# A change to a kernel

A Trainium2 kernel in raw Bass for eight cores. Each change is traced through the code before it is run; then its result is given, and at the end why.

## The inputs

From the reference program:

~~~python
kernel_name = 'mk_dlrm_tower_d1_rec_r8_3e640b'
~~~

The reference program's inputs, by name, type and shape, before any split over the cores:

~~~text
dense_ctx: float32 [2048, 16]
ids: int32 [2048, 32]
tbl_0: float32 [1250, 64]
tbl_1: float32 [1250, 64]
tbl_2: float32 [1000, 64]
tbl_3: float32 [12500, 64]
tbl_4: float32 [125000, 64]
tbl_5: float32 [1250, 64]
tbl_6: float32 [1000, 64]
tbl_7: float32 [1250, 64]
tbl_8: float32 [1250, 64]
tbl_9: float32 [125000, 64]
tbl_10: float32 [1000, 64]
tbl_11: float32 [12500, 64]
tbl_12: float32 [1000, 64]
tbl_13: float32 [1000, 64]
tbl_14: float32 [125000, 64]
tbl_15: float32 [1000, 64]
tbl_16: float32 [1000, 64]
tbl_17: float32 [12500, 64]
tbl_18: float32 [1250, 64]
tbl_19: float32 [1000, 64]
tbl_20: float32 [12500, 64]
tbl_21: float32 [1000, 64]
tbl_22: float32 [1250, 64]
tbl_23: float32 [1000, 64]
tbl_24: float32 [1000, 64]
tbl_25: float32 [1000, 64]
tbl_26: float32 [1250, 64]
tbl_27: float32 [1250, 64]
tbl_28: float32 [12500, 64]
tbl_29: float32 [12500, 64]
tbl_30: float32 [1000, 64]
tbl_31: float32 [1000, 64]
W_top1: float32 [512, 512]
b_top1: float32 [512]
W_top2: float32 [512, 256]
b_top2: float32 [256]
W_top3: float32 [256, 1]
L0_rec_kernel: float32 [64, 496, 64]
~~~

## The kernel

This version passes the check below.

~~~python
from contextlib import ExitStack
import numpy as np
import concourse.bass as bass
from concourse import mybir
F32 = mybir.dt.float32
I32 = mybir.dt.int32
U32 = mybir.dt.uint32
ALU = mybir.AluOpType
ACT = mybir.ActivationFunctionType
CORES = 8
BATCH, FIELDS, DIM, DENSE = 2048, 32, 64, 16
H1, H2 = 512, 256
N = BATCH // CORES
SUBS = N // 128
PAIRS = FIELDS * (FIELDS - 1) // 2
PHASES = FIELDS // 2
Z_BLOCKS = (PAIRS + DENSE) // 128
H1_BLOCKS, H2_BLOCKS = H1 // 128, H2 // 128
T_SLOTS = 3
PROD_SLOTS = 8
Z_BANK_PHASES = (1, 3, 5)
LOOKUP_FIELDS = {0: (2, 6), 2: (10, 12), 4: (13, 15), 6: (16, 19)}
LOOKUP_PHASES = list(LOOKUP_FIELDS)
LOOKUP_CHUNKS = 8
ORDER = [f for f in range(FIELDS) if all(f not in pair for pair in LOOKUP_FIELDS.values())]
for phase, pair in LOOKUP_FIELDS.items():
    ORDER[2 * phase:2 * phase] = pair
def pair_row(r, c):
    r, c = sorted((ORDER[r], ORDER[c]))
    return r * (FIELDS - 1) - r * (r - 1) // 2 + c - r - 1
def units_in_order():
    units = []
    for m in range(1, PHASES):
        left = list(range(m))
        if len(units) % 2:
            units.append((m, left.pop(min(1, m - 1))))
        if len(left) % 2:
            left = left[1:] + left[:1] if left[0] == 0 else left
        units += [(m, k) for k in left]
    return units
UNITS = units_in_order()
TAILS = PHASES // 2
K_COLS = len(UNITS) * 2 * DIM
def unit_col(m, k):
    return (m * (m - 1) // 2 + k) * 2 * DIM
def tail_col(t):
    return K_COLS + t * DIM
def plan():
    items = [(b[0], (a, b), None) for a, b in zip(UNITS[::2], UNITS[1::2])]
    half = max(i for i, item in enumerate(items) if item[0] <= PHASES // 2 - 1) + 1
    items.insert(half, (PHASES // 2 - 1, None, 0))
    items.append((PHASES - 1, None, 1))
    z_rows = [None] * (Z_BLOCKS * 128)
    for i, (_, units, group) in enumerate(items):
        bank, place = divmod(i // 2, 16)
        for q in range(4):
            row = 128 * (2 * bank + i % 2) + 32 * q + 2 * place
            if units is None:
                t = 4 * group + q
                z_rows[row] = pair_row(4 * t, 4 * t + 1)
                z_rows[row + 1] = pair_row(4 * t + 2, 4 * t + 3)
            else:
                m, k = units[q % 2]
                c = 2 * m + q // 2
                z_rows[row] = pair_row(2 * k, c)
                z_rows[row + 1] = pair_row(2 * k + 1, c)
    for j in range(2):
        for q in range(4):
            for e in range(2):
                z_rows[128 * (2 + j) + 32 * q + 30 + e] = PAIRS + 8 * j + 2 * q + e
    assert sorted(z_rows) == list(range(PAIRS + DENSE))
    return items, z_rows
HALVES = (slice(0, 64), slice(64, 128))
ITEM_LIST, Z_ROWS = plan()
ITEMS = len(ITEM_LIST)
FIRST_ITEM = [min(i for i, x in enumerate(ITEM_LIST) if x[0] >= m) for m in range(PHASES)]
POOL_ITEMS = [50, 54, 58]
def one_hots_before(item):
    chunks = [(n, j) for n in (2, 3) for j in range(LOOKUP_CHUNKS)]
    return chunks[4:][2 * item - 2:2 * item] if item else chunks[:4]
def transposed_before(p):
    return max(0, FIRST_ITEM[p] - (0 if p < 5 else 1 if p < 8 else 2))
def transpose_before(item):
    return [p for p in range(1, PHASES) if transposed_before(p) == item]
def gather_after(p, field):
    last = transposed_before(p) - 8
    return last if field else (last + transposed_before(p - 1) - 8) // 2
def by_vector(i):
    return i + 1 - sum(j <= i for j in POOL_ITEMS)
def wait_multiplied(engine, i, vector_sem, pool_sem):
    if i in POOL_ITEMS:
        engine.wait_ge(pool_sem, POOL_ITEMS.index(i) + 1)
    else:
        engine.wait_ge(vector_sem, by_vector(i))
def dlrm_tower(nc, ids, lookup_ids, lookup_rows, tables, lookup_tables, k_phases, k_tails, w1, b1, w2, b2, w3, dense,
               sel_in, ident_in, y_out):
    ctx = ExitStack()
    with ctx:
        def sb(name, shape, dt=F32):
            return ctx.enter_context(nc.sbuf_tensor(name, shape, dt))
        def psum(name, shape):
            return ctx.enter_context(nc.psum_tensor(name, shape, F32))
        def sem(name):
            return ctx.enter_context(nc.semaphore(name))
        k_sb = sb("k_sb", [128, K_COLS + TAILS * DIM])
        idx = sb("idx", [128, PHASES * 2 * SUBS], I32)
        wanted = sb("wanted", [128, len(LOOKUP_PHASES), 2, N], I32)
        row_of = sb("row_of", [128, LOOKUP_CHUNKS])
        stage = sb("stage", [128, PHASES, SUBS, 2, DIM])
        looked_in = sb("looked_in", [128, len(LOOKUP_PHASES), 2, LOOKUP_CHUNKS, DIM])
        e_t = sb("e_t", [128, PHASES, N])
        e_tail = sb("e_tail", [128, TAILS, N])
        prod = sb("prod", [128, PROD_SLOTS // 2, 4, 2, N])
        one_hot = [prod[:, 2 * n:2 * n + 2].rearrange("p a q j n -> p (a q j) n").rearrange(
            "p (c f) n -> p c f n", f=2) for n in range(2)]
        one_hot += [k_sb[:, unit_col(m, 0):unit_col(m, 0) + LOOKUP_CHUNKS * 2 * N].rearrange(
            "p (c f n) -> p c f n", c=LOOKUP_CHUNKS, f=2) for m in (13, 10)]
        t_sb = sb("t_sb", [128, 4, N])
        w1_sb = sb("w1_sb", [128, Z_BLOCKS, H1])
        w2_sb = sb("w2_sb", [128, H1_BLOCKS, H2])
        w3_sb = sb("w3_sb", [128, H2_BLOCKS])
        b1_sb = sb("b1_sb", [128, H1_BLOCKS])
        b2_sb = sb("b2_sb", [128, H2_BLOCKS])
        z_sb = sb("z_sb", [128, Z_BLOCKS, N])
        dense_sb = sb("dense_sb", [128, 2, N])
        h1_sb = sb("h1_sb", [128, H1_BLOCKS, N])
        h2_sb = sb("h2_sb", [128, H2_BLOCKS, N])
        y_sb = sb("y_sb", [1, N])
        sel = sb("sel", [128, 62])
        ident = sb("ident", [128, 128])
        t_ps = psum("t_ps", [128, T_SLOTS, 4, N])
        z_ps = psum("z_ps", [128, 2, N])
        e_ps = psum("e_ps", [128, 2, N])
        ident_loaded = sem("ident_loaded")
        sel_loaded = sem("sel_loaded")
        idx_loaded = sem("idx_loaded")
        rows_loaded = sem("rows_loaded")
        wanted_loaded = [sem(f"wanted_loaded{p}") for p in LOOKUP_PHASES]
        lookups_loaded = [sem(f"lookups_loaded{p}") for p in LOOKUP_PHASES]
        one_hot_ready = sem("one_hot_ready")
        k_loaded = [sem(f"k_loaded{m}") for m in range(PHASES)]
        dense_zeroed = sem("dense_zeroed")
        dense_loaded = sem("dense_loaded")
        mlp_weights_loaded = sem("mlp_weights_loaded")
        gathered = [sem(f"gathered{p}") for p in range(PHASES)]
        transposed = sem("transposed")
        e_t_ready = sem("e_t_ready")
        e_tail_ready = sem("e_tail_ready")
        items_formed = sem("items_formed")
        items_multiplied = sem("items_multiplied")
        items_copied = sem("items_copied")
        pool_multiplied = sem("pool_multiplied")
        items_summed = sem("items_summed")
        z_stored = sem("z_stored")
        h1_formed = sem("h1_formed")
        h1_stored = sem("h1_stored")
        h2_formed = sem("h2_formed")
        h2_stored = sem("h2_stored")
        y_formed = sem("y_formed")
        y_stored = sem("y_stored")
        y_written = sem("y_written")
        def e_out(p):
            return (z_ps if p in Z_BANK_PHASES else e_ps)[:, 0, :]
        def h1_out(n):
            return t_ps[:, 2, n, :]
        def prod_slot(i):
            return prod[:, i // 2 % (PROD_SLOTS // 2), :, i % 2, :]
        def by_pairs(chunks):
            return chunks.rearrange("p (a b) n -> p a b n", b=2)
        def rows_of(i):
            _, units, group = ITEM_LIST[i]
            if units is None:
                return by_pairs(e_tail[:, 4 * group:4 * group + 4, :])
            first, second = units[0][1], units[1][1]
            return e_t[:, first:second + 1:second - first, :].unsqueeze(1).to_broadcast([128, 2, 2, N])
        block = ctx.enter_context(nc.Block())
        @block.gpsimd
        def _(pool):
            nc.gpsimd.memset(dense_sb[:], 0.0).then_inc(dense_zeroed, 1)
            pool.wait_ge(idx_loaded, 16)
            for p in range(PHASES):
                if p in LOOKUP_PHASES:
                    continue
                for field in range(2):
                    if p >= 8:
                        pool.wait_ge(items_formed, gather_after(p, field))
                    elif p >= 5:
                        pool.wait_ge(e_t_ready, p - 3 + field)
                    for sub in range(SUBS):
                        column = (p * 2 + field) * SUBS + sub
                        pool.indirect_dma_start(
                            stage[:, p, sub, field, :], None, tables[2 * p + field],
                            bass.IndirectOffsetOnAxis(
                                ap=idx[:, column:column + 1].bitcast(U32), axis=0),
                        ).then_inc(gathered[p], 16)
            for n, i in enumerate(POOL_ITEMS):
                pool.wait_ge(items_summed, i // 2 * 2 - PROD_SLOTS + 2)
                pool.wait_ge(items_copied, n + 1)
                nc.gpsimd.tensor_tensor(
                    by_pairs(prod_slot(i)), by_pairs(t_sb[:]), rows_of(i), ALU.mult
                ).then_inc(pool_multiplied, 1)
        @block.sync
        def _(sp):
            def load_k(m):
                sp.dma_start(k_sb[:, unit_col(m, 0):unit_col(m, m)], k_phases[m]
                             ).then_inc(k_loaded[m], 16)
            def load_lookup(n):
                sp.dma_start(wanted[:, n], lookup_ids[:, n]).then_inc(wanted_loaded[n], 16)
                sp.dma_start(looked_in[:, n], lookup_tables[n]).then_inc(lookups_loaded[n], 16)
            sp.dma_start(idx[:], ids).then_inc(idx_loaded, 16)
            sp.dma_start(row_of[:], lookup_rows).then_inc(rows_loaded, 16)
            load_lookup(0)
            sp.wait_ge(lookups_loaded[0], 16)
            sp.dma_start(ident[:], ident_in).then_inc(ident_loaded, 16)
            load_lookup(1)
            load_k(1)
            sp.wait_ge(lookups_loaded[1], 16)
            load_k(2)
            load_k(3)
            load_lookup(2)
            load_k(4)
            sp.dma_start(sel[:], sel_in).then_inc(sel_loaded, 16)
            sp.wait_ge(lookups_loaded[2], 16)
            load_lookup(3)
            for m in range(5, 7):
                load_k(m)
            sp.wait_ge(dense_zeroed, 1)
            for q in range(4):
                sp.dma_start(dense_sb[32 * q + 30:32 * q + 32], dense[q]).then_inc(dense_loaded, 16)
            for m in range(7, PHASES):
                sp.wait_ge(e_t_ready, m - 3)
                load_k(m)
                if m == 7:
                    sp.dma_start(k_sb[:, K_COLS:], k_tails).then_inc(k_loaded[0], 16)
            for to, source in ((w1_sb, w1), (w2_sb, w2), (w3_sb, w3), (b1_sb, b1), (b2_sb, b2)):
                sp.dma_start(to[:], source).then_inc(mlp_weights_loaded, 16)
        @block.tensor
        def _(pe):
            def transpose_phase(p):
                before = p - 2 if p in Z_BANK_PHASES else p - 1 if p - 1 not in Z_BANK_PHASES else p - 2
                if before >= 0:
                    pe.wait_ge(e_tail_ready, before + 1)
                if p in LOOKUP_PHASES:
                    look_up(p)
                    return
                pe.wait_ge(gathered[p], 2 * SUBS * 16)
                for sub in range(SUBS):
                    last = nc.tensor.transpose(e_out(p)[:, sub * 128:(sub + 1) * 128],
                                               stage[:, p, sub].rearrange("p f d -> p (f d)"), ident[:])
                last.then_inc(transposed, 1)
            def look_up(p):
                n = LOOKUP_PHASES.index(p)
                pe.wait_ge(lookups_loaded[n], 16)
                for j in range(LOOKUP_CHUNKS):
                    pe.wait_ge(one_hot_ready, n * LOOKUP_CHUNKS + j + 1)
                    for field, here in enumerate(HALVES):
                        last = nc.tensor.matmul(e_out(p)[here], looked_in[:, n, field, j],
                                                one_hot[n][:, j, field],
                                                start=j == 0, stop=j == LOOKUP_CHUNKS - 1)
                last.then_inc(transposed, 1)
            def form(i):
                phase, units, group = ITEM_LIST[i]
                slot = i % T_SLOTS
                pe.wait_ge(e_t_ready, phase + 1)
                if i >= T_SLOTS:
                    wait_multiplied(pe, i - T_SLOTS, items_multiplied, items_copied)
                if units is None:
                    pe.wait_ge(k_loaded[0], 16)
                    for q in range(4):
                        t = 4 * group + q
                        col = tail_col(t)
                        for odd, here in enumerate(HALVES):
                            rows, m = HALVES[1 - odd], 2 * t + odd
                            last = nc.tensor.matmul(t_ps[here, slot, q, :], k_sb[rows, col:col + DIM],
                                                    e_t[rows, m, :], start=q % 2 == 0, stop=q % 2 == 1)
                else:
                    for m in sorted({m for m, _ in units}):
                        pe.wait_ge(k_loaded[m], 16)
                    for b, (m, k) in enumerate(units):
                        col = unit_col(m, k)
                        for a, rows in enumerate(HALVES):
                            last = nc.tensor.matmul(t_ps[:, slot, 2 * a + b, :],
                                                    k_sb[rows, col:col + 2 * DIM], e_t[rows, m, :],
                                                    start=b == 0, stop=b == 1)
                last.then_inc(items_formed, 1)
            def sum_two(i):
                if i == 0:
                    pe.wait_ge(sel_loaded, 16)
                    pe.wait_ge(e_tail_ready, Z_BANK_PHASES[-1] + 1)
                if i == 32:
                    pe.wait_ge(z_stored, 2)
                bank, place = divmod(i // 2, 16)
                selector = sel[:, 30 - 2 * place:62 - 2 * place]
                two = prod[:, i // 2 % (PROD_SLOTS // 2)]
                for j in range(2):
                    wait_multiplied(pe, i + j, items_multiplied, pool_multiplied)
                for q in range(4):
                    last = nc.tensor.matmul(z_ps[32 * q:32 * q + 32], selector, two[:, q],
                                            start=place == 0, stop=place == 15 or i == ITEMS - 2)
                last.then_inc(items_summed, 2)
            def h1_step(n, b, starts):
                return nc.tensor.matmul(h1_out(n), w1_sb[:, b, n * 128:(n + 1) * 128], z_sb[:, b, :],
                                        start=starts and b == 0 and n % 2 == 0,
                                        stop=b == Z_BLOCKS - 1 and n % 2 == 1)
            def h1_first_half(banks):
                for n in banks:
                    for b in range(Z_BLOCKS // 2):
                        h1_step(n, b, True)
            def mlp_end():
                for b in range(Z_BLOCKS // 2, Z_BLOCKS):
                    pe.wait_ge(z_stored, b + 1)
                    for n in range(H1_BLOCKS):
                        last = h1_step(n, b, False)
                        if b == Z_BLOCKS - 1 and n % 2:
                            last.then_inc(h1_formed, 2)
                for b in range(H1_BLOCKS):
                    pe.wait_ge(h1_stored, b + 1)
                    for j in range(H2_BLOCKS):
                        last = nc.tensor.matmul(t_ps[:, 0, 2 * j, :], w2_sb[:, b, j * 128:(j + 1) * 128],
                                                h1_sb[:, b, :], start=b == 0, stop=b == H1_BLOCKS - 1)
                        if b == H1_BLOCKS - 1:
                            last.then_inc(h2_formed, 1)
                for j in range(H2_BLOCKS):
                    pe.wait_ge(h2_stored, j + 1)
                    last = nc.tensor.matmul(t_ps[0:1, 1, 0, :], w3_sb[:, j:j + 1], h2_sb[:, j, :],
                                            start=j == 0, stop=j == H2_BLOCKS - 1)
                last.then_inc(y_formed, 1)
            look_up(0)
            pe.wait_ge(ident_loaded, 16)
            for i in range(ITEMS):
                for p in transpose_before(i):
                    transpose_phase(p)
                form(i)
                if i % 4 == 3 and i > 3:
                    sum_two(i - 7)
                    sum_two(i - 5)
            sum_two(ITEMS - 6)
            sum_two(ITEMS - 4)
            pe.wait_ge(mlp_weights_loaded, 5 * 16)
            pe.wait_ge(items_multiplied, by_vector(ITEMS - 3))
            h1_first_half((0, 1))
            sum_two(ITEMS - 2)
            h1_first_half((2, 3))
            mlp_end()
        @block.vector
        def _(dve):
            def multiply(i):
                if i >= PROD_SLOTS:
                    dve.wait_ge(items_summed, i // 2 * 2 - PROD_SLOTS + 2)
                if ITEM_LIST[i][1] is None:
                    dve.wait_ge(e_tail_ready, ITEM_LIST[i][0] + 1)
                else:
                    dve.wait_ge(e_t_ready, ITEM_LIST[i][0] + 1)
                dve.wait_ge(items_formed, i + 1)
                nc.vector.tensor_tensor(
                    by_pairs(prod_slot(i)), by_pairs(t_ps[:, i % T_SLOTS]), rows_of(i), ALU.mult
                ).then_inc(items_multiplied, 1)
            def one_hot_chunk(n, j):
                for field in range(2):
                    last = nc.vector.tensor_scalar(one_hot[n][:, j, field], wanted[:, n, field],
                                                   row_of[:, j:j + 1], None, ALU.is_equal)
                last.then_inc(one_hot_ready, 1)
            dve.wait_ge(rows_loaded, 16)
            for n in range(2):
                dve.wait_ge(wanted_loaded[n], 16)
                for j in range(LOOKUP_CHUNKS):
                    one_hot_chunk(n, j)
            for i in range(ITEMS):
                for n, j in one_hots_before(i):
                    if j == 0:
                        dve.wait_ge(wanted_loaded[n], 16)
                    one_hot_chunk(n, j)
                if i not in POOL_ITEMS:
                    multiply(i)
            dve.wait_ge(dense_loaded, 4 * 16)
            dve.wait_ge(items_summed, ITEMS)
            for j in range(2):
                nc.vector.tensor_tensor(z_sb[:, 2 + j, :], z_ps[:, j, :], dense_sb[:, j, :], ALU.add
                                        ).then_inc(z_stored, 1)
        @block.scalar
        def _(act):
            def copy_phase(p):
                act.wait_ge(transposed, p + 1)
                nc.scalar.copy(e_t[:, p, :], e_out(p)).then_inc(e_t_ready, 1)
                here = HALVES[p % 2]
                nc.scalar.copy(e_tail[here, p // 2, :], e_out(p)[here]).then_inc(e_tail_ready, 1)
            def copy_item(i):
                n = POOL_ITEMS.index(i)
                act.wait_ge(items_formed, i + 1)
                if n > 0:
                    act.wait_ge(pool_multiplied, n)
                nc.scalar.copy(t_sb[:], t_ps[:, i % T_SLOTS]).then_inc(items_copied, 1)
            def store_first_bank():
                act.wait_ge(items_summed, 32)
                for j in range(2):
                    nc.scalar.copy(z_sb[:, j, :], z_ps[:, j]).then_inc(z_stored, 1)
            def relu(to, source, bias):
                return nc.scalar.activation(to, source, ACT.Relu, bias=bias)
            act.wait_ge(rows_loaded, 16)
            nc.scalar.copy(y_sb[:, 0:1], row_of[0:1, 0:1])
            copy_phase(0)
            for i in range(ITEMS):
                for p in transpose_before(i):
                    copy_phase(p)
                if i in POOL_ITEMS:
                    copy_item(i)
                if i == 36:
                    store_first_bank()
            for n in range(H1_BLOCKS):
                act.wait_ge(h1_formed, n + 1)
                relu(h1_sb[:, n, :], h1_out(n), b1_sb[:, n:n + 1]
                     ).then_inc(h1_stored, 1)
            for j in range(H2_BLOCKS):
                act.wait_ge(h2_formed, j + 1)
                relu(h2_sb[:, j, :], t_ps[:, 0, 2 * j, :], b2_sb[:, j:j + 1]).then_inc(h2_stored, 1)
            act.wait_ge(y_formed, 1)
            nc.scalar.copy(y_sb[:], t_ps[0:1, 1, 0, :]).then_inc(y_stored, 1)
            act.wait_ge(y_stored, 1)
            act.dma_start(y_out, y_sb[:]).then_inc(y_written, 16)
            act.wait_ge(y_written, 16)
def kernel(**inputs):
    from concourse.bass_utils import run_bass_kernel_spmd
    nc = bass.Bass("TRN2", target_bir_lowering=False)
    repeated, per_core = {}, {}
    def declare(name, shape, dtype):
        return nc.dram_tensor(name, shape, mybir.dt.from_np(dtype), kind="ExternalInput").ap()
    def give(name, array):
        repeated[name] = np.ascontiguousarray(array)
        return declare(name, array.shape, array.dtype)
    def give_split(name, array):
        per_core[name] = np.ascontiguousarray(array)
        return declare(name, array.shape[1:], array.dtype)
    ordered = np.asarray(inputs["ids"])[:, ORDER]
    ids = ordered.reshape(CORES, SUBS, 128, FIELDS)
    ids = give_split("ids_in", ids.transpose(0, 2, 3, 1).reshape(CORES, 128, FIELDS * SUBS))
    wanted = ordered[:, [2 * p + field for p in LOOKUP_PHASES for field in range(2)]]
    wanted = wanted.reshape(CORES, 1, N, len(LOOKUP_PHASES), 2).transpose(0, 1, 3, 4, 2)
    wanted = give_split("lookup_ids_in", np.repeat(wanted, 128, axis=1))
    rows = np.arange(128 * LOOKUP_CHUNKS, dtype=np.float32).reshape(128, LOOKUP_CHUNKS)
    rows = give("lookup_rows_in", rows)
    dense = np.asarray(inputs["dense_ctx"]).reshape(CORES, N, 2, 4, 2)
    dense = give_split("dense_in", dense.transpose(0, 3, 4, 2, 1))
    looked_up = [f for pair in LOOKUP_FIELDS.values() for f in pair]
    tables = [None if f in looked_up else give(f"table_{f}", np.asarray(inputs[f"tbl_{f}"])) for f in ORDER]
    lookup_tables = []
    for p, pair in LOOKUP_FIELDS.items():
        both = np.zeros((128, 2, LOOKUP_CHUNKS, DIM), np.float32)
        for field, f in enumerate(pair):
            table = np.asarray(inputs[f"tbl_{f}"]).reshape(-1, LOOKUP_CHUNKS, DIM)
            both[:len(table), field] = table
        lookup_tables.append(give(f"lookup_table_{p}", both))
    k = np.asarray(inputs["L0_rec_kernel"])
    def weights(r, c):
        pair = k[:, pair_row(r, c), :]
        return pair if ORDER[r] < ORDER[c] else pair.T
    k_phases = [None]
    for m in range(1, PHASES):
        halves = [np.concatenate([weights(r, c) for r in range(2 * m)], axis=1) for c in (2 * m, 2 * m + 1)]
        k_phases.append(give(f"k{m}_in", np.concatenate(halves)))
    k_tails = give("k_tails_in", np.concatenate(
        [np.concatenate([weights(4 * t + 3, 4 * t + 2) for t in range(TAILS)], axis=1),
         np.concatenate([weights(4 * t, 4 * t + 1) for t in range(TAILS)], axis=1)]))
    w1 = give("w1_in", np.asarray(inputs["W_top1"])[Z_ROWS].reshape(Z_BLOCKS, 128, H1).transpose(1, 0, 2))
    b1 = give("b1_in", np.asarray(inputs["b_top1"]).reshape(H1_BLOCKS, 128).T)
    w2 = give("w2_in", np.asarray(inputs["W_top2"]).reshape(H1_BLOCKS, 128, H2).transpose(1, 0, 2))
    b2 = give("b2_in", np.asarray(inputs["b_top2"]).reshape(H2_BLOCKS, 128).T)
    w3 = give("w3_in", np.asarray(inputs["W_top3"]).reshape(H2_BLOCKS, 128).T)
    sel = np.zeros((128, 62), np.float32)
    sel[0:64, 30] = 1.0
    sel[64:128, 31] = 1.0
    sel = give("sel_in", sel)
    ident = give("ident_in", np.eye(128, dtype=np.float32))
    y = nc.dram_tensor("y_out", (1, N), F32, kind="ExternalOutput").ap()
    dlrm_tower(nc, ids, wanted, rows, tables, lookup_tables, k_phases, k_tails, w1, b1, w2, b2, w3, dense, sel, ident, y)
    in_maps = [{**repeated, **{name: a[core] for name, a in per_core.items()}} for core in range(CORES)]
    result = run_bass_kernel_spmd(nc, in_maps, core_ids=list(range(CORES)))
    return np.concatenate([result.results[core]["y_out"].reshape(N, 1) for core in range(CORES)])
~~~

## The check

Each version is built for the chip and then run in the instruction-level simulator with its race detector on. The run must end, and the outputs must be finite and agree with the reference within bounds. A version can fail by a data race, a semaphore race, a deadlock, NaN or inf, wrong values, a read of memory that it has not written, or a refusal by the build. The simulator fills memory that was never written with NaN and refuses most reads of bytes that still belong to an earlier tile. The race detector takes semaphore waits and drains, with what follows from them, as order. Queue order serves between TensorE's matmuls and transposes, except in the row-tile case below; on another engine it does not order a compute instruction's write after an earlier compute instruction's read, whatever the distance. It also counts as data races, when nothing orders them, two engines on one PSUM bank and 32-partition quadrant, reads included; two matmuls from different row tiles of one tiling mode into one bank and quadrant; and two Pool instructions in which different Q7 cores both read or both write the same 16 partitions, the cores being counted from each operand's start partition. A wait on an engine's compute instruction covers its earlier compute instructions. Most reads of SBUF or PSUM bytes last written under another tensor's name are refused, padding included.

## Change 1, to the kernel above

~~~diff
--- before.py
+++ after.py
@@ -3,6 +3,7 @@
 import concourse.bass as bass
 from concourse import mybir
 F32 = mybir.dt.float32
+F32R = mybir.dt.float32r
 I32 = mybir.dt.int32
 U32 = mybir.dt.uint32
 ALU = mybir.AluOpType
@@ -21,7 +22,10 @@
 Z_BANK_PHASES = (1, 3, 5)
 LOOKUP_FIELDS = {0: (2, 6), 2: (10, 12), 4: (13, 15), 6: (16, 19)}
 LOOKUP_PHASES = list(LOOKUP_FIELDS)
-LOOKUP_CHUNKS = 8
+ROWS = 8
+BITS = (4, 2, 1)
+LOOKED_UP_BEFORE = {0: 0, 2: 0, 4: 2, 6: 5}
+ROUND_AFTER = {1: 1, 3: 2, 5: 3}
 ORDER = [f for f in range(FIELDS) if all(f not in pair for pair in LOOKUP_FIELDS.values())]
 for phase, pair in LOOKUP_FIELDS.items():
     ORDER[2 * phase:2 * phase] = pair
@@ -75,9 +79,6 @@
 ITEMS = len(ITEM_LIST)
 FIRST_ITEM = [min(i for i, x in enumerate(ITEM_LIST) if x[0] >= m) for m in range(PHASES)]
 POOL_ITEMS = [50, 54, 58]
-def one_hots_before(item):
-    chunks = [(n, j) for n in (2, 3) for j in range(LOOKUP_CHUNKS)]
-    return chunks[4:][2 * item - 2:2 * item] if item else chunks[:4]
 def transposed_before(p):
     return max(0, FIRST_ITEM[p] - (0 if p < 5 else 1 if p < 8 else 2))
 def transpose_before(item):
@@ -85,6 +86,9 @@
 def gather_after(p, field):
     last = transposed_before(p) - 8
     return last if field else (last + transposed_before(p - 1) - 8) // 2
+LOOKUP_END = LOOKUP_PHASES[-1] + 1
+JOBS = [job for i in range(ITEMS)
+        for job in [(p, field) for p in LOOKUP_PHASES if LOOKED_UP_BEFORE[p] == i for field in range(2)] + [i]]
 def by_vector(i):
     return i + 1 - sum(j <= i for j in POOL_ITEMS)
 def wait_multiplied(engine, i, vector_sem, pool_sem):
@@ -92,7 +96,7 @@
         engine.wait_ge(pool_sem, POOL_ITEMS.index(i) + 1)
     else:
         engine.wait_ge(vector_sem, by_vector(i))
-def dlrm_tower(nc, ids, lookup_ids, lookup_rows, tables, lookup_tables, k_phases, k_tails, w1, b1, w2, b2, w3, dense,
+def dlrm_tower(nc, ids, lookup_ids, spread_in, counts_in, tables, lookup_tables, k_phases, k_tails, w1, b1, w2, b2, w3, dense,
                sel_in, ident_in, y_out):
     ctx = ExitStack()
     with ctx:
@@ -102,20 +106,26 @@
             return ctx.enter_context(nc.psum_tensor(name, shape, F32))
         def sem(name):
             return ctx.enter_context(nc.semaphore(name))
+        def over(shapes):
+            with ExitStack() as row:
+                return [row.enter_context(nc.sbuf_tensor(name, shape, F32R)) for name, shape in shapes]
         k_sb = sb("k_sb", [128, K_COLS + TAILS * DIM])
         idx = sb("idx", [128, PHASES * 2 * SUBS], I32)
-        wanted = sb("wanted", [128, len(LOOKUP_PHASES), 2, N], I32)
-        row_of = sb("row_of", [128, LOOKUP_CHUNKS])
+        wanted = sb("wanted", [len(LOOKUP_PHASES), 2 * N], I32)
+        wanted_at = sb("wanted_at", [len(LOOKUP_PHASES), 2 * N], I32)
+        wanted_f = sb("wanted_f", [len(LOOKUP_PHASES), 2 * N])
+        spread = sb("spread", [len(LOOKUP_PHASES), len(LOOKUP_PHASES), 128])
+        counts = sb("counts", [128, 1])
+        one_hot = sb("one_hot", [128, len(LOOKUP_PHASES), 2, N], F32R)
+        bits = sb("bits", [128, len(BITS), LOOKUP_END * 2 * SUBS], I32)
         stage = sb("stage", [128, PHASES, SUBS, 2, DIM])
-        looked_in = sb("looked_in", [128, len(LOOKUP_PHASES), 2, LOOKUP_CHUNKS, DIM])
+        lower, = over([("lower", [128, len(LOOKUP_PHASES), 2, ROWS * DIM])])
+        looked_in = sb("looked_in", [128, len(LOOKUP_PHASES), 2, ROWS * DIM])
         e_t = sb("e_t", [128, PHASES, N])
         e_tail = sb("e_tail", [128, TAILS, N])
         prod = sb("prod", [128, PROD_SLOTS // 2, 4, 2, N])
-        one_hot = [prod[:, 2 * n:2 * n + 2].rearrange("p a q j n -> p (a q j) n").rearrange(
-            "p (c f) n -> p c f n", f=2) for n in range(2)]
-        one_hot += [k_sb[:, unit_col(m, 0):unit_col(m, 0) + LOOKUP_CHUNKS * 2 * N].rearrange(
-            "p (c f n) -> p c f n", c=LOOKUP_CHUNKS, f=2) for m in (13, 10)]
         t_sb = sb("t_sb", [128, 4, N])
+        upper_first, = over([("upper_first", [128, 2, 2, ROWS * DIM])])
         w1_sb = sb("w1_sb", [128, Z_BLOCKS, H1])
         w2_sb = sb("w2_sb", [128, H1_BLOCKS, H2])
         w3_sb = sb("w3_sb", [128, H2_BLOCKS])
@@ -126,6 +136,8 @@
         h1_sb = sb("h1_sb", [128, H1_BLOCKS, N])
         h2_sb = sb("h2_sb", [128, H2_BLOCKS, N])
         y_sb = sb("y_sb", [1, N])
+        upper_last = sb("upper_last", [128, 2, 2, ROWS * DIM], F32R)
+        upper = [upper_first[:, 0], upper_first[:, 1], upper_last[:, 0], upper_last[:, 1]]
         sel = sb("sel", [128, 62])
         ident = sb("ident", [128, 128])
         t_ps = psum("t_ps", [128, T_SLOTS, 4, N])
@@ -134,10 +146,21 @@
         ident_loaded = sem("ident_loaded")
         sel_loaded = sem("sel_loaded")
         idx_loaded = sem("idx_loaded")
-        rows_loaded = sem("rows_loaded")
-        wanted_loaded = [sem(f"wanted_loaded{p}") for p in LOOKUP_PHASES]
+        counts_loaded = sem("counts_loaded")
+        wanted_loaded = sem("wanted_loaded")
+        spread_loaded = sem("spread_loaded")
         lookups_loaded = [sem(f"lookups_loaded{p}") for p in LOOKUP_PHASES]
+        upper_rounded = sem("upper_rounded")
+        lower_formed = sem("lower_formed")
+        ids_shifted = sem("ids_shifted")
+        bits_ready = sem("bits_ready")
+        wanted_ready = sem("wanted_ready")
+        wanted_spread = sem("wanted_spread")
         one_hot_ready = sem("one_hot_ready")
+        looked_up = sem("looked_up")
+        halved = sem("halved")
+        picked = sem("picked")
+        rows_copied = sem("rows_copied")
         k_loaded = [sem(f"k_loaded{m}") for m in range(PHASES)]
         dense_zeroed = sem("dense_zeroed")
         dense_loaded = sem("dense_loaded")
@@ -161,8 +184,18 @@
         y_written = sem("y_written")
         def e_out(p):
             return (z_ps if p in Z_BANK_PHASES else e_ps)[:, 0, :]
+        def slot_of(job):
+            return JOBS.index(job) % T_SLOTS
+        def looked_out(p, field):
+            return t_ps[:, slot_of((p, field))].rearrange("p (s a) (b d) -> p s (a b) d", s=SUBS, d=DIM)
+        def spread_out(n):
+            return t_ps[:, 1 + n // 2, n % 2 * 2:n % 2 * 2 + 2, :]
         def h1_out(n):
-            return t_ps[:, 2, n, :]
+            return t_ps[:, slot_of(ITEMS - 3), n, :]
+        def h2_out(j):
+            return t_ps[:, slot_of(ITEMS - 2), 2 * j, :]
+        def y_out_ps():
+            return t_ps[0:1, slot_of(ITEMS - 1), 0, :]
         def prod_slot(i):
             return prod[:, i // 2 % (PROD_SLOTS // 2), :, i % 2, :]
         def by_pairs(chunks):
@@ -205,10 +238,11 @@
                 sp.dma_start(k_sb[:, unit_col(m, 0):unit_col(m, m)], k_phases[m]
                              ).then_inc(k_loaded[m], 16)
             def load_lookup(n):
-                sp.dma_start(wanted[:, n], lookup_ids[:, n]).then_inc(wanted_loaded[n], 16)
                 sp.dma_start(looked_in[:, n], lookup_tables[n]).then_inc(lookups_loaded[n], 16)
             sp.dma_start(idx[:], ids).then_inc(idx_loaded, 16)
-            sp.dma_start(row_of[:], lookup_rows).then_inc(rows_loaded, 16)
+            sp.dma_start(wanted[:], lookup_ids).then_inc(wanted_loaded, 16)
+            sp.dma_start(spread[:], spread_in).then_inc(spread_loaded, 16)
+            sp.dma_start(counts[:], counts_in).then_inc(counts_loaded, 16)
             load_lookup(0)
             sp.wait_ge(lookups_loaded[0], 16)
             sp.dma_start(ident[:], ident_in).then_inc(ident_loaded, 16)
@@ -241,29 +275,46 @@
                 if before >= 0:
                     pe.wait_ge(e_tail_ready, before + 1)
                 if p in LOOKUP_PHASES:
-                    look_up(p)
-                    return
-                pe.wait_ge(gathered[p], 2 * SUBS * 16)
+                    pe.wait_ge(rows_copied, 2 * LOOKUP_PHASES.index(p) + 2)
+                else:
+                    pe.wait_ge(gathered[p], 2 * SUBS * 16)
                 for sub in range(SUBS):
                     last = nc.tensor.transpose(e_out(p)[:, sub * 128:(sub + 1) * 128],
                                                stage[:, p, sub].rearrange("p f d -> p (f d)"), ident[:])
                 last.then_inc(transposed, 1)
-            def look_up(p):
+            def spread_ids():
+                pe.wait_ge(spread_loaded, 16)
+                pe.wait_ge(wanted_ready, 1)
+                for n in range(len(LOOKUP_PHASES)):
+                    nc.tensor.matmul(spread_out(n), spread[:, n], wanted_f[:], start=True, stop=True
+                                     ).then_inc(wanted_spread, 1)
+            def wait_slot(job):
+                at = JOBS.index(job)
+                if at < T_SLOTS:
+                    pe.wait_ge(one_hot_ready, len(LOOKUP_PHASES))
+                elif isinstance(JOBS[at - T_SLOTS], tuple):
+                    p, field = JOBS[at - T_SLOTS]
+                    pe.wait_ge(rows_copied, 2 * LOOKUP_PHASES.index(p) + field + 1)
+                else:
+                    wait_multiplied(pe, JOBS[at - T_SLOTS], items_multiplied, items_copied)
+            def look_up(p, field):
                 n = LOOKUP_PHASES.index(p)
-                pe.wait_ge(lookups_loaded[n], 16)
-                for j in range(LOOKUP_CHUNKS):
-                    pe.wait_ge(one_hot_ready, n * LOOKUP_CHUNKS + j + 1)
-                    for field, here in enumerate(HALVES):
-                        last = nc.tensor.matmul(e_out(p)[here], looked_in[:, n, field, j],
-                                                one_hot[n][:, j, field],
-                                                start=j == 0, stop=j == LOOKUP_CHUNKS - 1)
-                last.then_inc(transposed, 1)
+                wait_slot((p, field))
+                slot = slot_of((p, field))
+                out = [t_ps[:, slot, 2 * sub:2 * sub + 2] for sub in range(SUBS)]
+                rows = [one_hot[:, n, field, sub * 128:(sub + 1) * 128] for sub in range(SUBS)]
+                pe.wait_ge(upper_rounded, 2 * n + field + 1)
+                for sub in range(SUBS):
+                    nc.tensor.matmul(out[sub], rows[sub], upper[n][:, field], start=True, stop=False)
+                pe.wait_ge(lower_formed, 2 * n + field + 1)
+                for sub in range(SUBS):
+                    last = nc.tensor.matmul(out[sub], rows[sub], lower[:, n, field], start=False, stop=True)
+                last.then_inc(looked_up, 1)
             def form(i):
                 phase, units, group = ITEM_LIST[i]
-                slot = i % T_SLOTS
+                slot = slot_of(i)
                 pe.wait_ge(e_t_ready, phase + 1)
-                if i >= T_SLOTS:
-                    wait_multiplied(pe, i - T_SLOTS, items_multiplied, items_copied)
+                wait_slot(i)
                 if units is None:
                     pe.wait_ge(k_loaded[0], 16)
                     for q in range(4):
@@ -316,20 +367,30 @@
                 for b in range(H1_BLOCKS):
                     pe.wait_ge(h1_stored, b + 1)
                     for j in range(H2_BLOCKS):
-                        last = nc.tensor.matmul(t_ps[:, 0, 2 * j, :], w2_sb[:, b, j * 128:(j + 1) * 128],
+                        last = nc.tensor.matmul(h2_out(j), w2_sb[:, b, j * 128:(j + 1) * 128],
                                                 h1_sb[:, b, :], start=b == 0, stop=b == H1_BLOCKS - 1)
                         if b == H1_BLOCKS - 1:
                             last.then_inc(h2_formed, 1)
                 for j in range(H2_BLOCKS):
                     pe.wait_ge(h2_stored, j + 1)
-                    last = nc.tensor.matmul(t_ps[0:1, 1, 0, :], w3_sb[:, j:j + 1], h2_sb[:, j, :],
+                    last = nc.tensor.matmul(y_out_ps(), w3_sb[:, j:j + 1], h2_sb[:, j, :],
                                             start=j == 0, stop=j == H2_BLOCKS - 1)
                 last.then_inc(y_formed, 1)
-            look_up(0)
-            pe.wait_ge(ident_loaded, 16)
+            spread_ids()
             for i in range(ITEMS):
+                for p in LOOKUP_PHASES:
+                    if LOOKED_UP_BEFORE[p] == i and p != 2:
+                        look_up(p, 0)
+                        look_up(p, 1)
+                if i == 0:
+                    pe.wait_ge(ident_loaded, 16)
+                    transpose_phase(0)
+                    transpose_phase(1)
+                    look_up(2, 0)
+                    look_up(2, 1)
                 for p in transpose_before(i):
-                    transpose_phase(p)
+                    if p > 1:
+                        transpose_phase(p)
                 form(i)
                 if i % 4 == 3 and i > 3:
                     sum_two(i - 7)
@@ -353,23 +414,49 @@
                     dve.wait_ge(e_t_ready, ITEM_LIST[i][0] + 1)
                 dve.wait_ge(items_formed, i + 1)
                 nc.vector.tensor_tensor(
-                    by_pairs(prod_slot(i)), by_pairs(t_ps[:, i % T_SLOTS]), rows_of(i), ALU.mult
+                    by_pairs(prod_slot(i)), by_pairs(t_ps[:, slot_of(i)]), rows_of(i), ALU.mult
                 ).then_inc(items_multiplied, 1)
-            def one_hot_chunk(n, j):
+            def form_lower(n):
                 for field in range(2):
-                    last = nc.vector.tensor_scalar(one_hot[n][:, j, field], wanted[:, n, field],
-                                                   row_of[:, j:j + 1], None, ALU.is_equal)
-                last.then_inc(one_hot_ready, 1)
-            dve.wait_ge(rows_loaded, 16)
-            for n in range(2):
-                dve.wait_ge(wanted_loaded[n], 16)
-                for j in range(LOOKUP_CHUNKS):
-                    one_hot_chunk(n, j)
+                    dve.wait_ge(upper_rounded, 2 * n + field + 1)
+                    nc.vector.tensor_tensor(lower[:, n, field], looked_in[:, n, field], upper[n][:, field],
+                                            ALU.subtract).then_inc(lower_formed, 1)
+            def pick(p):
+                n = LOOKUP_PHASES.index(p)
+                half = ROWS
+                for step, _ in enumerate(BITS):
+                    half //= 2
+                    for field in range(2):
+                        if step == 0:
+                            dve.wait_ge(looked_up, 2 * n + field + 1)
+                        else:
+                            dve.wait_ge(halved, 4 * n + 2 * step + field - 1)
+                        column = (2 * p + field) * SUBS
+                        rows = looked_out(p, field)
+                        nc.vector.copy_predicated(
+                            rows[:, :, 0:half],
+                            bits[:, step, column:column + SUBS].unsqueeze(2).unsqueeze(3).to_broadcast(
+                                [128, SUBS, half, DIM]),
+                            rows[:, :, half:2 * half]).then_inc(picked if half == 1 else halved, 1)
+            dve.wait_ge(wanted_loaded, 16)
+            nc.vector.tensor_scalar(wanted_at[:], wanted[:], 3, None, ALU.arith_shift_right).then_inc(ids_shifted, 1)
+            dve.wait_ge(idx_loaded, 16)
+            for step, bit in enumerate(BITS):
+                nc.vector.tensor_scalar(bits[:, step], idx[:, 0:LOOKUP_END * 2 * SUBS], bit, None, ALU.bitwise_and
+                                        ).then_inc(bits_ready, 1)
+            dve.wait_ge(ids_shifted, 1)
+            nc.vector.tensor_copy(wanted_f[:], wanted_at[:]).then_inc(wanted_ready, 1)
+            dve.wait_ge(counts_loaded, 16)
+            for n in range(len(LOOKUP_PHASES)):
+                dve.wait_ge(wanted_spread, n + 1)
+                nc.vector.tensor_scalar(one_hot[:, n], spread_out(n), counts[:, 0:1], None, ALU.is_equal
+                                        ).then_inc(one_hot_ready, 1)
+            dve.wait_ge(bits_ready, len(BITS))
             for i in range(ITEMS):
-                for n, j in one_hots_before(i):
-                    if j == 0:
-                        dve.wait_ge(wanted_loaded[n], 16)
-                    one_hot_chunk(n, j)
+                for p in LOOKUP_PHASES:
+                    if LOOKED_UP_BEFORE[p] == i:
+                        form_lower(LOOKUP_PHASES.index(p))
+                        pick(p)
                 if i not in POOL_ITEMS:
                     multiply(i)
             dve.wait_ge(dense_loaded, 4 * 16)
@@ -389,19 +476,33 @@
                 act.wait_ge(items_formed, i + 1)
                 if n > 0:
                     act.wait_ge(pool_multiplied, n)
-                nc.scalar.copy(t_sb[:], t_ps[:, i % T_SLOTS]).then_inc(items_copied, 1)
+                nc.scalar.copy(t_sb[:], t_ps[:, slot_of(i)]).then_inc(items_copied, 1)
             def store_first_bank():
                 act.wait_ge(items_summed, 32)
                 for j in range(2):
                     nc.scalar.copy(z_sb[:, j, :], z_ps[:, j]).then_inc(z_stored, 1)
+            def copy_rows(p):
+                for field in range(2):
+                    act.wait_ge(picked, 2 * LOOKUP_PHASES.index(p) + field + 1)
+                    nc.scalar.copy(stage[:, p, :, field, :], looked_out(p, field)[:, :, 0]).then_inc(rows_copied, 1)
+            def round_upper(n):
+                act.wait_ge(lookups_loaded[n], 16)
+                for field in range(2):
+                    nc.scalar.copy(upper[n][:, field], looked_in[:, n, field]).then_inc(upper_rounded, 1)
             def relu(to, source, bias):
                 return nc.scalar.activation(to, source, ACT.Relu, bias=bias)
-            act.wait_ge(rows_loaded, 16)
-            nc.scalar.copy(y_sb[:, 0:1], row_of[0:1, 0:1])
+            act.wait_ge(counts_loaded, 16)
+            nc.scalar.copy(y_sb[:, 0:1], counts[0:1, 0:1])
+            round_upper(0)
+            copy_rows(0)
             copy_phase(0)
             for i in range(ITEMS):
                 for p in transpose_before(i):
+                    if p in LOOKUP_PHASES:
+                        copy_rows(p)
                     copy_phase(p)
+                    if p in ROUND_AFTER:
+                        round_upper(ROUND_AFTER[p])
                 if i in POOL_ITEMS:
                     copy_item(i)
                 if i == 36:
@@ -412,9 +513,9 @@
                      ).then_inc(h1_stored, 1)
             for j in range(H2_BLOCKS):
                 act.wait_ge(h2_formed, j + 1)
-                relu(h2_sb[:, j, :], t_ps[:, 0, 2 * j, :], b2_sb[:, j:j + 1]).then_inc(h2_stored, 1)
+                relu(h2_sb[:, j, :], h2_out(j), b2_sb[:, j:j + 1]).then_inc(h2_stored, 1)
             act.wait_ge(y_formed, 1)
-            nc.scalar.copy(y_sb[:], t_ps[0:1, 1, 0, :]).then_inc(y_stored, 1)
+            nc.scalar.copy(y_sb[:], y_out_ps()).then_inc(y_stored, 1)
             act.wait_ge(y_stored, 1)
             act.dma_start(y_out, y_sb[:]).then_inc(y_written, 16)
             act.wait_ge(y_written, 16)
@@ -434,19 +535,21 @@
     ids = ordered.reshape(CORES, SUBS, 128, FIELDS)
     ids = give_split("ids_in", ids.transpose(0, 2, 3, 1).reshape(CORES, 128, FIELDS * SUBS))
     wanted = ordered[:, [2 * p + field for p in LOOKUP_PHASES for field in range(2)]]
-    wanted = wanted.reshape(CORES, 1, N, len(LOOKUP_PHASES), 2).transpose(0, 1, 3, 4, 2)
-    wanted = give_split("lookup_ids_in", np.repeat(wanted, 128, axis=1))
-    rows = np.arange(128 * LOOKUP_CHUNKS, dtype=np.float32).reshape(128, LOOKUP_CHUNKS)
-    rows = give("lookup_rows_in", rows)
+    wanted = give_split("lookup_ids_in", wanted.reshape(CORES, N, len(LOOKUP_PHASES), 2).transpose(
+        0, 2, 3, 1).reshape(CORES, len(LOOKUP_PHASES), 2 * N))
+    spread = np.repeat(np.eye(len(LOOKUP_PHASES), dtype=np.float32)[:, :, None], 128, axis=2)
+    spread = give("spread_in", spread)
+    counts = np.arange(128, dtype=np.float32).reshape(128, 1)
+    counts = give("counts_in", counts)
     dense = np.asarray(inputs["dense_ctx"]).reshape(CORES, N, 2, 4, 2)
     dense = give_split("dense_in", dense.transpose(0, 3, 4, 2, 1))
     looked_up = [f for pair in LOOKUP_FIELDS.values() for f in pair]
     tables = [None if f in looked_up else give(f"table_{f}", np.asarray(inputs[f"tbl_{f}"])) for f in ORDER]
     lookup_tables = []
     for p, pair in LOOKUP_FIELDS.items():
-        both = np.zeros((128, 2, LOOKUP_CHUNKS, DIM), np.float32)
+        both = np.zeros((128, 2, ROWS * DIM), np.float32)
         for field, f in enumerate(pair):
-            table = np.asarray(inputs[f"tbl_{f}"]).reshape(-1, LOOKUP_CHUNKS, DIM)
+            table = np.asarray(inputs[f"tbl_{f}"]).reshape(-1, ROWS * DIM)
             both[:len(table), field] = table
         lookup_tables.append(give(f"lookup_table_{p}", both))
     k = np.asarray(inputs["L0_rec_kernel"])
@@ -471,7 +574,7 @@
     sel = give("sel_in", sel)
     ident = give("ident_in", np.eye(128, dtype=np.float32))
     y = nc.dram_tensor("y_out", (1, N), F32, kind="ExternalOutput").ap()
-    dlrm_tower(nc, ids, wanted, rows, tables, lookup_tables, k_phases, k_tails, w1, b1, w2, b2, w3, dense, sel, ident, y)
+    dlrm_tower(nc, ids, wanted, spread, counts, tables, lookup_tables, k_phases, k_tails, w1, b1, w2, b2, w3, dense, sel, ident, y)
     in_maps = [{**repeated, **{name: a[core] for name, a in per_core.items()}} for core in range(CORES)]
     result = run_bass_kernel_spmd(nc, in_maps, core_ids=list(range(CORES)))
     return np.concatenate([result.results[core]["y_out"].reshape(N, 1) for core in range(CORES)])
~~~

### Trace

1. Hunks in order.
 - `F32R` is added. `LOOKUP_CHUNKS` becomes `ROWS`, `BITS`, `LOOKED_UP_BEFORE` and `ROUND_AFTER`.
 - `one_hots_before` goes. `LOOKUP_END` and `JOBS` arrive.
 - `over` allocates `lower` and `upper_first` and frees them at once, so later tensors take the same bytes. `one_hot` no longer lies over `prod` and `k_sb`. `wanted` shrinks to 4 partitions.
 - New semaphores, and PSUM slots now come from `slot_of`. The h1, h2 and y outputs follow it.
 - SP loads wanted, spread and counts.
 - PE gets `spread_ids`, `wait_slot` and a float32r `look_up`; lookup phases are now transposed too.
 - DVE gets `form_lower`, `pick`, shifts, masks and one-hots. ACT gets `copy_rows` and `round_upper`.
 - The host reshapes the inputs.

2. Does SBUF still fit? Bytes per partition:
 - k_sb 63488, idx 256, wanted, wanted_at, wanted_f and spread 4 × 2048 = 8192, counts 4, one_hot 8192, bits 336: 80468.
 - stage, looked_in and e_t 3 × 16384: 129620. e_tail 8192, prod 32768, t_sb 4096: 174676.
 - w1 8192, w2 4096, w3, b1 and b2 32, z 4096, dense 2048, h1 4096, h2 2048, y 1024: 200308.
 - upper_last 8192, sel 248, ident 512: 209260.
 
 The Trainium skill's SBUF page leaves about 208 KiB. The margin is about 3,500 bytes, more than the rounding of the few small tensors. PSUM keeps 6 + 1 + 1 banks.

3. Aliases. `lower` is 4·2·512·4 = 16384 bytes, exactly `looked_in`, allocated next at the same address. `form_lower` reads `looked_in[:, n, field]` and writes `lower[:, n, field]` element onto element. Can ACT still be reading? No: `dve.wait_ge(upper_rounded, 2 * n + field + 1)`. Is `looked_in` read after `lower` lands? ACT's read is before and DVE's is the same instruction; PE reads only the name `lower`. A later table load touches another n.

 `upper_first` is 8192 bytes, the size of `w1_sb`. The w1 DMA is issued after `sp.wait_ge(e_t_ready, m - 3)` with m = 15, value 12, so phase 11 was transposed. PE's lookups for phases 0 and 2 precede that in its queue, and PE waited `lower_formed`, which covers DVE's reads. ACT's writes precede its own later increments. Both names are written before they are read.

4. Slots. UNITS give items 0 (phase 2), 1 and 2 (3), 3 and 4 (4), 5 and 6 (5), 7 (6), 10 (7). ITEMS = 62. JOBS starts (0,0), (0,1), (2,0), (2,1), 0, 1, (4,0), (4,1), 2, 3, 4, (6,0), (6,1), 5, 6. Job 3 is slot 0, item 0 is at 4 in slot 1, and item i ≥ 5 sits at i + 8. PE emits lookups 0, transposes 0 and 1, lookups 2, transpose 2, form 0, transpose 3, form 1, lookups 4, form 2, transpose 4, form 3, transpose 5, form 4, lookups 6, form 5, transpose 6, form 6: the same job order.

5. Does a start-up wait cycle exist? DVE shifts `wanted`, makes three masks and converts, `wanted_ready` = 1. PE spreads four times, DVE makes four one-hots. ACT rounds table 0 on its own waits. DVE forms lower 1 and 2; PE increments `looked_up` to 2; DVE picks; ACT copies rows to 2; PE transposes 0, then 1, which needs only its gather. ACT's `copy_phase(1)` allows `round_upper(1)`, values 3 and 4. Transpose 1 was placed ahead of `look_up(2, 0)`, and that closes the cycle question. Job 3 waits `rows_copied` 1, form 0 waits 2, form 1 waits 3.

6. Middle. Lookup (4,0) waits `rows_copied` 4. (4,1) waits item 0's multiply, which DVE issues before `form_lower(2)`. `round_upper(2)` follows ACT's phase 3, already transposed at item 1. Form 3 waits `rows_copied` 5. (6,0) and (6,1) wait items 2 and 3; `round_upper(3)` follows phase 5, transposed at item 4. Form 6 waits 7 and form 7 waits 8. All advance.

7. End. Items 59, 60 and 61 are jobs 67, 68 and 69, slots 1, 2 and 0. h1 uses slot 1 after `items_multiplied` reaches `by_vector(59)`. h2 and y use slots 2 and 0 after `sum_two(60)` waited both products.

8. Bank conflicts. `spread_out` n = 0..3 takes banks 2, 3, 4 and 5, one each, so DVE on n and PE on n + 1 are apart. Lookups start only at `one_hot_ready` 4. A lookup's sub 0 and sub 1 are the slot's two banks, each opened by its own `start=True`, 512 columns each. While ACT copies field 0, DVE works on field 1 in another slot. PE returns to a slot only through `one_hot_ready`, `rows_copied`, a multiply wait or, after a Pool item, `items_copied`.

9. `pick` counts. `halved` rises by 4 per table: step 0 gives 4n+1 and 4n+2, step 1 gives 4n+3 and 4n+4. The waits are 4n + 2·step + field − 1: step 1 waits 4n+1 and 4n+2, step 2 waits 4n+3 and 4n+4. Each covers its own field's earlier write. `picked` gives 2n+1 and 2n+2, as `copy_rows` waits. These are read-after-write on one engine, and the Vector page's warning that the drain does not protect them is met by the waits.

10. Values. A table row holds ids 8r..8r+7. One-hot compares id >> 3 with the partition, at most 127. Bit 4 moves rows 4..7 onto 0..3, bit 2 moves 2..3, bit 1 moves 1. Mask column (2p + field)·2 + sub matches `ids`, 28 columns for phases 0 to 6. Output partition is the sample within sub, as in `stage`. `looked_out` merges (a b) with strides 256 and 64, valid. Upper plus rounded remainder restores nearly fp32 precision, and both are accumulated in fp32.

11. Operands. `copy_predicated` takes an int32 SBUF mask and one PSUM data input and writes fp32 PSUM. The PSUM page allows one PSUM tensor input. Whether the instruction also counts its destination as an input, the Trainium skill does not say. The float32r matmuls have both operands produced as F32R. Masks 4, 2 and 1 are nonzero int32. Spread is K = 4 in row tile 0 only, with no second row tile of its tiling mode in that bank. The 4-partition `wanted_f` is fully written.

12. Weighing. No unordered pair, cycle or count error appears. The riskiest access is `lower` over `looked_in`, closed by `dve.wait_ge(upper_rounded, 2 * n + field + 1)`; next is `upper_first` under `w1_sb`, closed by the `e_t_ready` wait of 12. What remains is builder acceptance of the predicated copy or of float32r. The forecast is a pass.

Verdict before the run: it passes the check (chance of passing: 77 in 100).

### Result

The version passed the check.

## Why change 1 passed

A near version failed with a data race:

~~~text
RaceCondition: Single-core race (core 0)
READ(wanted_at) without proper synchronization with prior op WRITE(wanted_at) which is DVE instruction #1, but this READ is only synchronized with DVE instructions through #0.
Prior Instruction I-1028 : DVE TensorScalarPtr out=[dt.int32@wanted_at_set:[[512, 4], [1, 512]]] in=[dt.int32@wanted_set:[[512, 4], [1, 512]], 3] op0=AluOpType.arith_shift_right reverse0=False op1=AluOpType.bypass reverse1=False apply_transpose=False is_tensor_scalar_addr=False is_scalar_tensor_tensor=False is_tensor_tensor_scan=False negate_second_output=False 
[cut]
~~~

From that version to this one (the hunks that bear on the fault; 8 others are left out):

~~~diff
--- before.py
+++ after.py
@@ -153,9 +153,13 @@
         upper_rounded = sem("upper_rounded")
         lower_formed = sem("lower_formed")
+        ids_shifted = sem("ids_shifted")
+        bits_ready = sem("bits_ready")
         wanted_ready = sem("wanted_ready")
         wanted_spread = sem("wanted_spread")
         one_hot_ready = sem("one_hot_ready")
         looked_up = sem("looked_up")
+        halved = sem("halved")
         picked = sem("picked")
+        rows_copied = sem("rows_copied")
         k_loaded = [sem(f"k_loaded{m}") for m in range(PHASES)]
         dense_zeroed = sem("dense_zeroed")
@@ -416,34 +422,40 @@
                     nc.vector.tensor_tensor(lower[:, n, field], looked_in[:, n, field], upper[n][:, field],
                                             ALU.subtract).then_inc(lower_formed, 1)
-            def pick(p, field):
+            def pick(p):
                 n = LOOKUP_PHASES.index(p)
-                dve.wait_ge(looked_up, 2 * n + field + 1)
-                column = (2 * p + field) * SUBS
-                shape = [128, SUBS, DIM]
-                rows = t_ps[:, slot_of((p, field))].rearrange("p (s a) (b d) -> p s (a b) d", s=SUBS, d=DIM)
-                for row in range(ROWS):
-                    last = nc.vector.copy_predicated(
-                        stage[:, p, :, field, :],
-                        picks[:, column:column + SUBS, row:row + 1].to_broadcast(shape), rows[:, :, row])
-                last.then_inc(picked, 1)
+                half = ROWS
+                for step, _ in enumerate(BITS):
+                    half //= 2
+                    for field in range(2):
+                        if step == 0:
+                            dve.wait_ge(looked_up, 2 * n + field + 1)
+                        else:
+                            dve.wait_ge(halved, 4 * n + 2 * step + field - 1)
+                        column = (2 * p + field) * SUBS
+                        rows = looked_out(p, field)
+                        nc.vector.copy_predicated(
+                            rows[:, :, 0:half],
+                            bits[:, step, column:column + SUBS].unsqueeze(2).unsqueeze(3).to_broadcast(
+                                [128, SUBS, half, DIM]),
+                            rows[:, :, half:2 * half]).then_inc(picked if half == 1 else halved, 1)
             dve.wait_ge(wanted_loaded, 16)
-            nc.vector.tensor_scalar(wanted_at[:], wanted[:], 3, None, ALU.arith_shift_right)
+            nc.vector.tensor_scalar(wanted_at[:], wanted[:], 3, None, ALU.arith_shift_right).then_inc(ids_shifted, 1)
+            dve.wait_ge(idx_loaded, 16)
+            for step, bit in enumerate(BITS):
+                nc.vector.tensor_scalar(bits[:, step], idx[:, 0:LOOKUP_END * 2 * SUBS], bit, None, ALU.bitwise_and
+                                        ).then_inc(bits_ready, 1)
+            dve.wait_ge(ids_shifted, 1)
             nc.vector.tensor_copy(wanted_f[:], wanted_at[:]).then_inc(wanted_ready, 1)
-            dve.wait_ge(idx_loaded, 16)
             dve.wait_ge(counts_loaded, 16)
-            nc.vector.tensor_scalar(row_in[:], idx[:, 0:LOOKUP_END * 2 * SUBS], ROWS - 1, None, ALU.bitwise_and)
-            shape = [128, LOOKUP_END * 2 * SUBS, ROWS]
-            nc.vector.tensor_tensor(picks[:], row_in[:].unsqueeze(2).to_broadcast(shape),
-                                    counts[:, 1:].unsqueeze(1).to_broadcast(shape), ALU.is_equal)
             for n in range(len(LOOKUP_PHASES)):
                 dve.wait_ge(wanted_spread, n + 1)
                 nc.vector.tensor_scalar(one_hot[:, n], spread_out(n), counts[:, 0:1], None, ALU.is_equal
                                         ).then_inc(one_hot_ready, 1)
+            dve.wait_ge(bits_ready, len(BITS))
             for i in range(ITEMS):
                 for p in LOOKUP_PHASES:
                     if LOOKED_UP_BEFORE[p] == i:
                         form_lower(LOOKUP_PHASES.index(p))
-                        pick(p, 0)
-                        pick(p, 1)
+                        pick(p)
                 if i not in POOL_ITEMS:
                     multiply(i)
~~~

The easiest break is a Vector read of data that Vector has just written. The near version ran the shift into `wanted_at` with no increment, then at once `nc.vector.tensor_copy(wanted_f[:], wanted_at[:])`. The message names exactly that pair: the read was synchronized only through DVE instruction #0, while the shift is #1. This version adds `.then_inc(ids_shifted, 1)` to the shift and `dve.wait_ge(ids_shifted, 1)` ahead of the copy. Three mask instructions now stand between them, but the detector takes order from the wait.

The near version had the same gap at `row_in`, written by `bitwise_and` and read by the instruction that forms `picks`. The run stopped before showing it. Here `bits` replaces both, and `dve.wait_ge(bits_ready, len(BITS))` waits for 3 before the first `pick`. Inside `pick`, the halving in PSUM is ordered by `halved`: for n = 0, step 1 waits 1 and 2, and step 2 waits 3 and 4, each its own field's previous write.

The rule comes from the message and the stated check: Vector queue order does not order a read after a write. The Trainium skill's VectorE: DVE Perf Modes page agrees that the DRAIN does not make this safe. It measured stale statistics and stale tail columns on trn2. This pair on a chip: not run.

The trace in hindsight. The forecast was right. Step 9 did the most useful work: it recounted `halved` and tied it to the Vector page's read-after-write warning. Step 5 only listed the shift, masks and conversion, and no step quoted `dve.wait_ge(ids_shifted, 1)` or `dve.wait_ge(bits_ready, len(BITS))`, the waits guarding the same hazard. Step 12's claim of no unordered pair therefore holds, but rested on an incomplete check, and its choice of riskiest access missed the place where the near version failed. The pass settles, for build and simulator, the doubts in steps 11 and 12: `copy_predicated` with its data input and output in PSUM, and the float32r matmuls, are accepted. It says nothing of the chip's behaviour.

To carry over. When a change adds a chain of small Vector instructions that prepare ids, masks or partial picks, check for every read of a Vector result that a semaphore wait or, for a read by Vector itself, an explicit drain covers its producer, even with other Vector instructions in between.
